# A change to a kernel

A Trainium2 kernel in raw Bass for eight cores. Each change is traced through the code before it is run; then its result is given, and at the end why.

## The inputs

From the reference program:

~~~python
kernel_name = 'mk_conv_preact_d2_conv_nchw2048_r2_bb03f7'
~~~

The reference program's inputs, by name, type and shape, before any split over the cores:

~~~text
x: float32 [4, 1024, 32, 32]
L0_conv_w_hw: float32 [32, 32, 1, 1]
L0_conv_b_hw: float32 [32]
L0_conv_gn_w: float32 [32]
L0_conv_gn_b: float32 [32]
L0_conv_w_b1: float32 [32, 32, 3, 3]
L0_conv_b_b1: float32 [32]
L0_conv_a_b1: float32 [1]
L0_conv_w_b2: float32 [32, 32, 3, 3]
L0_conv_b_b2: float32 [32]
L0_conv_a_b2: float32 [1]
L0_conv_w_cat: float32 [32, 64, 1, 1]
L0_conv_b_cat: float32 [32]
L1_conv_w_hw: float32 [32, 32, 1, 1]
L1_conv_b_hw: float32 [32]
L1_conv_gn_w: float32 [32]
L1_conv_gn_b: float32 [32]
L1_conv_w_b1: float32 [32, 32, 3, 3]
L1_conv_b_b1: float32 [32]
L1_conv_a_b1: float32 [1]
L1_conv_w_b2: float32 [32, 32, 3, 3]
L1_conv_b_b2: float32 [32]
L1_conv_a_b2: float32 [1]
L1_conv_w_cat: float32 [32, 64, 1, 1]
L1_conv_b_cat: float32 [32]
~~~

## The kernel

This version passes the check below. Parts that the changes do not touch are left out, as marked.

~~~python
from contextlib import ExitStack
import numpy as np
import concourse.bass as bass
from concourse import mybir
from concourse.alu_op_type import AluOpType as ALU
ACT = mybir.ActivationFunctionType
F32 = mybir.dt.float32
F16 = mybir.dt.float16
BF16 = mybir.dt.bfloat16
I32 = mybir.dt.int32
AX = mybir.AxisListType
CORES = 8
P = 128
B, CH, H, W = 4, 1024, 32, 32
CG = 32
G = P // CG
NPIX = H * W
TILES = B * CH // P // CORES
EPS = 1e-5
LAYERS = 2
LAST = LAYERS * TILES - 1
GX = 256
SHIFTS = (-1, 0, 1, 3)
PITCH = W + 2
LEAD = 2
SLOTS = H + 1
PADDED = LEAD + SLOTS * PITCH + 2
CONV_BASE = (0, -1)
CONV_DX = ((-1, 0, 1), (-2, 0, 2))
CONV_BLOCKS = ((0, 1, 2, None), (0, None, 1, 2))
HALF = NPIX // 2
HROWS = H // 2
VEC = ("b_hw", "gn_w", "gn_b", "b_b1", "b_b2", "b_cat", "a_b1", "a_b2")
NV = len(VEC)
C_CONV = NV
N_SMALL = C_CONV + 2 * 3 * CG
C_CATN = 0
C_CATT = 2 * P
N_CAT = 4 * P
REPS = 3
HLS = 3
class Inst:
    def __init__(self, n):
        self.n = n
    def __add__(self, d):
        return Inst(self.n + d)
    def __sub__(self, d):
        return Inst(self.n - d)
    @property
    def live(self):
        return 0 <= self.n <= LAST
    @property
    def layer(self):
        return self.n // TILES
    @property
    def parity(self):
        return self.n % 2
    @property
    def tile(self):
        return self.n % TILES
    @property
    def before(self):
        return Inst(self.n - TILES)
    @property
    def after(self):
        return Inst(self.n + TILES)
    def done(self, per=1):
        return (self.n + 1) * per
    @property
    def whole(self):
        return [(self.n + 1, slice(0, NPIX))]
    @property
    def parts(self):
        if self.n < LAST:
            return self.whole
        return [(self.n + 1 + i, slice(i * HALF, (i + 1) * HALF)) for i in range(2)]
def half(stage, i):
    def on_half(n):
        stage(n, n.parts[i:i + 1])
    return on_half
def run_steps(prologue, order, epilogue):
    ahead = set()
    for stage, n in prologue:
        stage(Inst(n))
        ahead.add((stage, n))
    for n in range(LAST):
        for stage, offset in order:
            if Inst(n + offset).live and (stage, n + offset) not in ahead:
                stage(Inst(n + offset))
    for stage, offset in epilogue:
        stage(Inst(LAST + offset))
def build(nc, x_in, par_in, hw_in, cat_in, out):
    with ExitStack() as ctx:
        def sb(name, shape, dt=F32):
            return ctx.enter_context(nc.sbuf_tensor(name, shape, dt))
        def psum(name, shape):
            return ctx.enter_context(nc.psum_tensor(name, shape, F32))
        sems = {}
        def sem(name):
            if name not in sems:
                sems[name] = ctx.enter_context(nc.semaphore(name))
            return sems[name]
# ... lines 103 to 112 left out
        def col(name, la, k=None):
            return single[name][:, la:la + 1] if k is None else pair[name][:, la, k:k + 1]
# ... lines 115 to 119 left out
        ones_all = sb("ones_all", [P, P])
# ... lines 121 to 138 left out
        rep = [sb(f"rep{i}", [P, G, 2, PADDED], F16) for i in range(REPS)]
# ... lines 140 to 153 left out
        SM = {}
        def sm(name, n, width=1):
            if name not in SM:
                SM[name] = (sum(w for _, w in SM.values()), width)
            at, w = SM[name]
            assert at + w <= 48
            return small[:, n.n % 4, at:at + w]
        keep = sb("keep", [P, TILES])
        mt = sb("mt", [P, TILES])
        zps = [psum(f"zps{k}", [P, NPIX]) for k in range(2)]
        wps = psum("wps", [P, NPIX])
        sps = psum("sps", [P, 512])
        hps = psum("hps", [P, 512])
        LARGEST, LARGEST_CAT, SHARES = slice(0, 2 * LAYERS), slice(4, 4 + LAYERS), slice(8, 8 + 2 * LAYERS)
        HW_OUT = slice(0, 2 * H)
        MEAN, VAR, LOGIT, KAPPA = slice(0, 1), slice(4, 5), slice(8, 9), slice(12, 13)
        MOMENTS = slice(VAR.start, VAR.start + 2)
        def weights_bank(n):
            return zps[0] if n.n == LAST else wps
        def sum_of(n):
            return pre[0] if n.n == LAST else wsum
        def share_bank(n):
            return sps if n.n == LAST else hps
        def img(ap):
            return ap.rearrange("p (h w) -> p h w", w=W)
        def need(eng, name, n, per=1):
            if n.live:
                eng.wait_ge(sem(name), n.done(per))
        def sum_x(n):
            return sm("mom", n, 2)[:, 0:1]
        def sum_sq(n):
            return sm("mom", n, 2)[:, 1:2]
        def need_sums(eng, n):
            if n.layer == 0:
                need(eng, "sx", n)
            else:
                need(eng, "xnew", n.before)
        COPIES = [(g, s) for s in range(len(SHIFTS)) for g in range(G)]
        FIRST_BLOCKS = G * (len(SHIFTS) - 1)
        def need_first_blocks(eng, n):
            eng.wait_ge(sem(f"rep{n.n % REPS}"), 16 * (n.n // REPS + 1) * FIRST_BLOCKS)
        def need_last_block(eng, n):
            eng.wait_ge(sem(f"rep_last{n.n % REPS}"), 16 * (n.n // REPS + 1) * G)
        def x_of(n):
            return xin[n.tile] if n.layer == 0 else xmid[n.tile]
        FIRST_HALVES = [(f"load0_{i}", slice(i * HALF, (i + 1) * HALF)) for i in range(2)]
        def need_x(eng, n):
            if n.layer == 0:
                for name in (s for s, _ in FIRST_HALVES) if n.n == 0 else (f"load{n.tile}",):
                    eng.wait_ge(sem(name), 16)
            else:
                need(eng, "xnew", n.before)
        def replicate(eng, n):
            need(eng, "l", n)
            need(eng, "z2", n - REPS)
            eng.wait_ge(sem("pads"), HLS + 2 * REPS)
            src, dst = hl[n.n % HLS], rep[n.n % REPS]
            for g, s in COPIES:
                shift = SHIFTS[s]
                r0 = max(0, shift - 1)
                r1 = min(H, H + shift)
                at = LEAD + (r0 - shift + 1) * PITCH
                size = (r1 - r0) * PITCH
                eng.dma_start(
                    dst[s * CG:(s + 1) * CG, g, :, at:at + size],
                    src[g * CG:(g + 1) * CG, :, r0 * PITCH:r0 * PITCH + size],
                ).then_inc(sem(f"rep_last{n.n % REPS}" if s == len(SHIFTS) - 1 else f"rep{n.n % REPS}"), 16)
        block = ctx.enter_context(nc.Block())
        @block.sync
        def _(sp):
            for half_sem, at in FIRST_HALVES:
                sp.dma_start(xin[0][:, at], x_in[0][:, at]).then_inc(sem(half_sem), 16)
            sp.dma_start(par[:], par_in).then_inc(sem("par"), 16)
            def load(n):
                sp.dma_start(xin[n.tile][:], x_in[n.tile]).then_inc(sem(f"load{n.tile}"), 16)
            def load_hw(n):
                sp.dma_start(w_hw[:], hw_in).then_inc(sem("w_hw"), 16)
            def load_cat(n):
                sp.dma_start(w_cat[:], cat_in).then_inc(sem("w_cat"), 16)
            def replicate_all(n):
                replicate(sp, n)
            def store(n):
                if n.layer == 1:
                    for i, (count, at) in enumerate(n.parts):
                        if n.n == LAST - 1:
                            sp.wait_ge(sem("fin_pool"), 1)
                        else:
                            sp.wait_ge(sem("fin"), count - TILES - (n.n == LAST))
                        sp.dma_start(out[n.tile][:, at], yout[n.tile][:, at]).then_inc(sem(f"store{n.tile}_{i}"), 16)
            run_steps([(load, 1), (load_hw, 0), (load, 2), (load_cat, 0), (load, 3), (replicate_all, 0), (replicate_all, 1)],
                      [(replicate_all, 2), (store, -2)],
                      [(store, -2), (store, -1), (store, 0)])
            for n in range(TILES, LAST + 1):
                for i, _ in enumerate(Inst(n).parts):
                    sp.wait_ge(sem(f"store{n % TILES}_{i}"), 16)
        @block.gpsimd
        def _(pool):
            g = nc.gpsimd
            chain = [0]
            def then(ins):
                chain[0] += 1
                ins.then_inc(sem("setup_pool"), 1)
                pool.wait_ge(sem("setup_pool"), chain[0])
            then(g.memset(ones_blk[:], 0.0))
            for i in range(G):
                at = slice(i * CG, (i + 1) * CG)
                g.memset(ones_blk[at, at], 1.0).then_inc(sem("blocks"), 1)
            pool.wait_ge(sem("blocks"), G)
            g.memset(ones_all[:], 1.0).then_inc(sem("ones_all"), 1)
            g.memset(nums[:, 0:1], -0.5)
            g.memset(nums[:, 1:2], 0.5)
# ... lines 265 to 272 left out
            for i in range(REPS):
                g.memset(rep[i][:, :, :, 0:head], 0.0).then_inc(sem("pads"), 1)
                g.memset(rep[i][:, :, :, tail:PADDED], 0.0).then_inc(sem("pads"), 1)
            def deviation(n):
                need(pool, "veps", n)
                g.tensor_tensor(sm("rs", n, 2), sm("veps", n, 2), nums[:, 0:2], ALU.pow).then_inc(sem("rs"), 1)
                need(pool, "rs", n)
                g.tensor_tensor(sm("nmr", n), sm("negm", n), sm("rs", n, 2)[:, 0:1], ALU.mult).then_inc(sem("nmr"), 1)
            def normalise(n):
                need(pool, "xnew", n - 4)
                need(pool, "wsum", n - 3)
                g.tensor_scalar(gx[n.n % 4][:], x_of(n)[:], sm("negm", n), sm("rs", n, 2)[:, 0:1],
                                ALU.add, ALU.mult).then_inc(sem("gx"), 1)
            def half_scale(n):
                g.tensor_tensor(sm("hr", n), sm("rs", n, 2)[:, 0:1], nums[:, 4:5], ALU.mult).then_inc(sem("hr"), 1)
            def low(n):
                need(pool, "gx", n)
                need(pool, "h", n)
                dst = hl[n.n % HLS][:, :, :].rearrange("p e (h w) -> p e h w", w=PITCH)
                g.tensor_tensor(dst[:, 1, :, 0:W], img(gx[n.n % 4][:]), dst[:, 0, :, 0:W],
                                ALU.subtract).then_inc(sem("l"), 1)
            def scale_blocks(n):
                pool.wait_ge(sem("bases"), 1)
                for la in range(LAYERS):
                    g.tensor_scalar(v12_blk[:, la], ones_blk[:], col("v12", la), 0.0, ALU.mult, ALU.add).then_inc(sem("v12_blk"), 1)
                    g.tensor_scalar(v12_hi[:, la], ones_blk[:], col("v12", la), 0.0, ALU.mult, ALU.add).then_inc(sem("v12_blk"), 1)
            def scale_bases(n):
                for la in range(LAYERS):
                    g.tensor_scalar(v_blk[:, la], ones_blk[:], col("v_base", la), 0.0, ALU.mult, ALU.add).then_inc(sem("v_blk"), 1)
            def gate_columns(n):
                need(pool, "thw", n)
                g.tensor_scalar(colp1[n.n % 4][:], thw[n.n % 4][:, H:2 * H], 1.0, 1.0, ALU.add,
                                ALU.mult).then_inc(sem("colp1"), 1)
                need(pool, "colp1", n)
                need(pool, "gate", n - 2)
                need(pool, "gx", n)
                need(pool, "pre_c", n - 2)
                cols = colp1[n.n % 4][:].unsqueeze(1).broadcast_to([P, H, W])
                g.tensor_tensor(img(gate1[n.parity][:]), img(gx[n.n % 4][:]), cols, ALU.mult).then_inc(sem("gate1"), 1)
            def gate_mean(n):
                need(pool, "gate", n)
                g.tensor_tensor(sm("negmu", n), sm("gsum", n), nums[:, 2:3], ALU.mult).then_inc(sem("negmu"), 1)
            def gate_rstd(n):
                need(pool, "sqg", n)
                g.tensor_tensor(sm("vg", n), sm("gsq", n), nums[:, 3:4], ALU.add).then_inc(sem("vg"), 1)
                need(pool, "vg", n)
                g.tensor_tensor(sm("rg", n), sm("vg", n), nums[:, 0:1], ALU.pow).then_inc(sem("rg"), 1)
                need(pool, "rg", n)
                if n.n == 0:
                    pool.wait_ge(sem("bases"), 1)
                g.tensor_tensor(sm("rwv", n), sm("rg", n), col("gn_w_v", n.layer), ALU.mult).then_inc(sem("rwv"), 1)
                g.tensor_tensor(sm("rw", n), sm("rg", n), col("gn_w_n", n.layer), ALU.mult).then_inc(sem("rw"), 1)
                need(pool, "rw", n)
                need(pool, "negmu", n)
                g.tensor_scalar(sm("shift", n), sm("rw", n), sm("negmu", n), vec["gn_b"][n.layer],
                                ALU.mult, ALU.add).then_inc(sem("shift"), 1)
            def totals(n):
                g.tensor_scalar(sm("cx", n), sm("negm", n), float(NPIX), sum_x(n),
                                ALU.mult, ALU.add).then_inc(sem("cx"), 1)
# ... lines 332 to 336 left out
                else:
                    slot = slice(n.tile, n.tile + 1)
                    pool.wait_ge(sem("keep"), n.tile + 1)
                    g.tensor_scalar(mt[:, slot], keep[:, slot], sm("negm", n), 0.5 / GX,
                                    ALU.subtract, ALU.mult).then_inc(sem("mty"), 1)
# ... lines 342 to 344 left out
                if n.n == 0:
                    pool.wait_ge(sem("weights"), 1)
                scales = pair["scale"][:, n.layer]
                g.tensor_tensor(sm("gs", n, 2), scales, sm("gsumx", n).broadcast_to([P, 2]), ALU.mult).then_inc(sem("gs"), 1)
            def final(n):
                pool.wait_ge(sem("mty"), n.tile + 1)
                need(pool, "xnew", n)
                y = yout[n.tile]
                g.tensor_scalar(y[:], y[:], 0.5 / GX, mt[:, n.tile:n.tile + 1], ALU.mult, ALU.add).then_inc(sem("fin_pool"), 1)
            run_steps([(deviation, 0), (normalise, 0), (half_scale, 0), (deviation, 1), (normalise, 1), (low, 1),
                       (half_scale, 1), (deviation, 2), (half_scale, 2), (normalise, 2), (low, 2), (gate_columns, 0),
                       (gate_columns, 1), (totals, 0), (gate_mean, 0), (scale_blocks, 0), (gate_rstd, 0), (scale_bases, 0)],
                      [(gate_mean, 0), (gate_columns, 1), (deviation, 2), (half_scale, 2), (normalise, 2), (low, 2),
                       (gate_rstd, 0), (totals, 1)],
                      [(gate_mean, 0), (gate_rstd, 0), (final, -1)])
        @block.scalar
        def _(act):
            a = nc.scalar
            act.wait_ge(sem("blocks"), G)
            group_mean = 1.0 / (CG * NPIX)
            for blk, value in ((mean_blk, group_mean), (var_blk, group_mean / GX ** 2), (half_blk, 0.5)):
                a.activation(blk[:], ones_blk[:], ACT.Identity, scale=value).then_inc(sem("scaled_blocks"), 1)
            def softmax_gn_b(n):
                act.wait_ge(sem("negbmax"), 1)
                for la in range(LAYERS):
                    a.activation(col("e11", la), vec["gn_b"][la], ACT.Exp, bias=col("negbmax", la)).then_inc(sem("e11"), 1)
                    a.activation(gnb_e[:, la], gnb_all[:, la], ACT.Exp, bias=col("negbmax", la),
                                 accum_out=col("e11sum", la)).then_inc(sem("e11"), 1)
            def scale_cat(n):
                act.wait_ge(sem("w_cat"), 16)
                act.wait_ge(sem("weights"), 1)
                for la in range(LAYERS):
                    for k in range(2):
                        at = C_CATT + k * P
                        a.activation(cat_t[:, la, k], w_cat[:, la, at:at + P], ACT.Identity,
                                     scale=col("unscale", la, k)).then_inc(sem("cat_t"), 1)
            def square_x(n):
                need_x(act, n)
                need(act, "sqx", n - 1)
# ... lines 384 to 391 left out
                a.activation(junk[0][:], x_of(n)[:], ACT.Square, bias=sm("negm", n),
                             accum_out=sum_sq(n)).then_inc(sem("sqx"), 1)
            def high(n):
                need(act, "nmr", n)
                if (n - HLS).live:
                    need_first_blocks(act, n - HLS)
                    need_last_block(act, n - HLS)
                need(act, "wgx", n - HLS)
                dst = hl[n.n % HLS][:, :, :].rearrange("p e (h w) -> p e h w", w=PITCH)
                a.activation(dst[:, 0, :, 0:W], img(x_of(n)[:]), ACT.Identity, bias=sm("nmr", n),
                             scale=sm("rs", n, 2)[:, 0:1]).then_inc(sem("h"), 1)
            def gate_input(n):
                need(act, "negm", n)
                need(act, "rows", n)
                need(act, "xs", n)
                need(act, "hw", n - 4)
                a.activation(hwin[n.n % 4][:], xs[n.n % 4][:], ACT.Identity, bias=sm("negm", n),
                             scale=1.0 / W).then_inc(sem("hwin"), 1)
            def gates(n):
                need(act, "hw", n)
                need(act, "hr", n)
                if n.n == 0:
                    act.wait_ge(sem("scaled_vec"), 1)
                a.activation(thw[n.n % 4][:], sps[:, HW_OUT], ACT.Tanh, bias=col("half_b_hw", n.layer),
                             scale=sm("hr", n)).then_inc(sem("thw"), 1)
            def square_gate(n):
                need(act, "negmu", n)
                need(act, "sqg", n - 1)
                a.activation(junk[1][:], gate[n.parity][:], ACT.Square, bias=sm("negmu", n),
                             accum_out=sm("gsq", n)).then_inc(sem("sqg"), 1)
            def slope_conv(n, k, parts):
                need(act, f"pre{k + 1}", n - 1)
                la = n.layer
                for count, at in parts:
                    act.wait_ge(sem(f"z{k + 1}"), count)
                    a.activation(slope[k][:, at], zps[k][:, at], ACT.Identity, bias=col("slope_b", la, k),
                                 scale=vec[f"a_b{k + 1}"][la]).then_inc(sem(f"slope{k + 1}"), 1)
            def slope1(n):
                slope_conv(n, 0, n.whole)
            def slope2(n, parts=None):
                slope_conv(n, 1, parts or n.parts)
            def exponent(n):
                need(act, "negmax", n)
                a.activation(sm("e", n), lrep[n.n % 4][:, 0:1], ACT.Exp, bias=sm("negmax", n)).then_inc(sem("exp"), 1)
                a.activation(eall[n.n % 4][:], lall[n.n % 4][:], ACT.Exp, bias=sm("negmax", n),
                             accum_out=sm("esum", n)).then_inc(sem("esum"), 1)
            def constant_terms(n):
                need(act, "rsum", n)
                a.activation(sm("x21", n), sm("e", n), ACT.Identity, scale=sm("rsum", n)).then_inc(sem("x21"), 1)
                need(act, "shift", n)
                need(act, "x21", n)
                a.activation(sm("c", n), sm("x21", n), ACT.Identity, bias=col("k0", n.layer),
                             scale=sm("shift", n)).then_inc(sem("c"), 1)
            def kappa(n):
                need(act, "kappa", n)
                a.activation(sm("kap", n), share_bank(n)[:, KAPPA], ACT.Identity).then_inc(sem("kap"), 1)
            def tanh_weights(n, parts=None):
                need(act, "kap", n)
                for count, at in parts or n.parts:
                    act.wait_ge(sem("w"), count)
                    w = weights_bank(n)[:, at]
                    a.activation(w, w, ACT.Tanh, bias=sm("kap", n),
                                 scale=col("half_tanh", n.layer)).then_inc(sem("tanhw"), 1)
            def final(n, parts=None):
                if n.layer == 1:
                    act.wait_ge(sem("mty"), n.tile + 1)
                    y = yout[n.tile]
                    for count, at in parts or n.parts:
                        act.wait_ge(sem("xnew"), count)
                        a.activation(y[:, at], y[:, at], ACT.Identity, bias=mt[:, n.tile:n.tile + 1], scale=0.5 / GX).then_inc(sem("fin"), 1)
            run_steps([(square_x, 0), (high, 0), (square_x, 1), (high, 1), (square_x, 2), (gate_input, 0), (gates, 0),
                       (softmax_gn_b, 0), (high, 2), (scale_cat, 0), (gate_input, 1), (gates, 1), (gate_input, 2),
                       (square_x, 3), (slope1, 0), (slope2, 0), (square_gate, 0)],
                      [(slope2, -1), (gates, 1), (square_gate, 0), (square_x, 2), (exponent, -1),
                       (slope1, 0), (constant_terms, -1), (final, -2), (high, 2), (kappa, -1), (tanh_weights, -1),
                       (gate_input, 2)],
                      [(slope2, -1), (square_gate, 0), (exponent, -1), (slope1, 0), (constant_terms, -1), (final, -2),
                       (half(slope2, 0), 0), (half(slope2, 1), 0), (exponent, 0), (constant_terms, 0),
                       (kappa, -1), (tanh_weights, -1), (kappa, 0), (half(tanh_weights, 0), 0),
                       (half(tanh_weights, 1), 0), (half(final, 0), 0), (half(final, 1), 0)])
        @block.vector
        def _(dve):
            v = nc.vector
            chain = [0]
            def then(ins):
                chain[0] += 1
                ins.then_inc(sem("setup_dve"), 1)
                dve.wait_ge(sem("setup_dve"), chain[0])
# ... lines 480 to 482 left out
            def vec_of(name):
                return par[:, :, VEC.index(name)]
            def largest_conv(la):
                def stage(n):
                    dve.wait_ge(sem("par"), 16)
                    for k in range(2):
                        at = C_CONV + k * 3 * CG
                        v.tensor_reduce(wmax[:, 2 * la + k:2 * la + k + 1], par[:, la, at:at + 3 * CG], AX.X, ALU.max,
                                        apply_absolute_value=True).then_inc(sem("wmax"), 1)
                return stage
            def largest_cat(n):
                dve.wait_ge(sem("w_cat"), 16)
                for la in range(LAYERS):
                    v.tensor_reduce(wmax[:, 2 * LAYERS + la:2 * LAYERS + la + 1], w_cat[:, la, C_CATN:C_CATN + 2 * P], AX.X,
                                    ALU.max, apply_absolute_value=True).then_inc(sem("wmax_cat"), 1)
            def setup_vectors(n):
                then(v.tensor_copy(gnb_rep[:], vec_of("gn_b").unsqueeze(2).broadcast_to([P, LAYERS, CG])))
                for la in range(LAYERS):
                    ins = v.transpose(gnb_all[:, la], gnb_rep[:, la])
                then(ins)
                v.tensor_reduce(single["negbmax"][:], gnb_all[:], AX.X, ALU.max, negate=True).then_inc(sem("negbmax"), 1)
                v.tensor_scalar(single["half_b_hw"][:], vec_of("b_hw"), 0.5, None, ALU.mult).then_inc(sem("scaled_vec"), 1)
                then(v.tensor_scalar(single["gn_w_n"][:], vec_of("gn_w"), float(NPIX) ** 0.5, None, ALU.mult))
            def power_of_two(bound, largest):
                then(v.tensor_scalar(bound, largest, 2.0 ** -20, None, ALU.max))
                then(v.tensor_scalar(bound.bitcast(I32), bound.bitcast(I32), 0x7F800000, None, ALU.bitwise_and))
            def setup_scales(n):
                dve.wait_ge(sem("largest"), 1)
                power_of_two(p2[:, 0:2 * LAYERS], wps[:, LARGEST])
                p2_conv = p2[:, 0:2 * LAYERS].rearrange("p (l k) -> p l k", k=2)
                v.tensor_scalar(unscale, p2_conv, 2.0 ** -14 / GX, None, ALU.mult)
                then(v.reciprocal(scale, p2_conv))
                then(v.tensor_scalar(scale, scale, 2.0 ** 14, None, ALU.mult))
                v.scalar_tensor_tensor(bias, b_conv, float(GX), scale, ALU.mult, ALU.mult)
            def setup_weights(n):
                for la in range(LAYERS):
                    for k in range(2):
                        at = C_CONV + k * 3 * CG
                        ins = v.tensor_scalar(wscaled[:, la, k, :], par[:, la, at:at + 3 * CG], col("scale", la, k), None,
                                              ALU.mult)
                then(ins)
                v.tensor_tensor(slope_b, bias, alpha, ALU.mult)
                whole = wscaled[:].rearrange("p l k x -> p (l k x)")
                hi, lo = (w[:].rearrange("p l k d o -> p (l k d o)") for w in (whi, wlo))
                then(v.tensor_copy(hi, whole))
                v.tensor_tensor(lo, whole, hi, ALU.subtract).then_inc(sem("weights"), 1)
            def setup_shares(n):
                dve.wait_ge(sem("e11"), 2 * LAYERS)
                then(v.reciprocal(single["x11"][:], single["e11sum"][:]))
                v.tensor_tensor(single["x11"][:], single["x11"][:], single["e11"][:], ALU.mult).then_inc(sem("x11"), 1)
                dve.wait_ge(sem("x11"), 1)
                v.tensor_tensor(single["k0"][:], single["x11"][:], vec_of("b_cat"), ALU.mult)
# ... lines 535 to 558 left out
            def setup_low_blocks(n):
                dve.wait_ge(sem("bases"), 1)
                dve.wait_ge(sem("v12_blk"), 2 * LAYERS)
                v.tensor_tensor(v12_lo[:], v12_blk[:], v12_hi[:], ALU.subtract).then_inc(sem("consts"), 1)
            def row_sums(n):
                if n.n == 0:
                    for i, (name, at) in enumerate(FIRST_HALVES):
                        dve.wait_ge(sem(name), 16)
                        ins = v.tensor_reduce(xs[0][:, i * HROWS:(i + 1) * HROWS], img(xin[0][:, at]), AX.X, ALU.add)
                else:
                    need_x(dve, n)
                    ins = v.tensor_reduce(xs[n.n % 4][:, 0:H], img(x_of(n)[:]), AX.X, ALU.add)
                ins.then_inc(sem("rows"), 1)
                if n.layer == 0:
                    need(dve, "rows", n)
                    v.tensor_reduce(sum_x(n), xs[n.n % 4][:, 0:H], AX.X, ALU.add).then_inc(sem("sx"), 1)
            def column_sums(n):
                v.tensor_reduce(xs[n.n % 4][:, H:2 * H], x_of(n)[:].rearrange("p (h w) -> p w h", w=W), AX.X,
                                ALU.add).then_inc(sem("xs"), 1)
            def pivot(n):
                need_sums(dve, n)
                first = x_of(n)[:, 0:1]
                v.tensor_scalar(sm("twice", n), first, 2.0, None, ALU.mult).then_inc(sem("twice"), 1)
                v.tensor_scalar(sm("around", n), first, -float(NPIX), sum_x(n), ALU.mult,
                                ALU.add).then_inc(sem("around"), 1)
            def mean(n):
                need(dve, "m", n)
                v.tensor_scalar(sm("negm", n), hps[:, MEAN], -1.0, None, ALU.mult).then_inc(sem("negm"), 1)
# ... lines 587 to 611 left out
                                       ALU.add).then_inc(sem("var_x"), 1)
                dve.wait_ge(sem("var_x"), n.tile + 1)
                v.tensor_scalar(sm("veps", n, 2), sm("var", n).broadcast_to([P, 2]), 0.0, 4 * EPS, ALU.max,
                                ALU.add).then_inc(sem("veps"), 1)
            def low(n):
                need(dve, "gx", n)
                need(dve, "h", n)
                dst = hl[n.n % HLS][:, :, :].rearrange("p e (h w) -> p e h w", w=PITCH)
                v.tensor_tensor(dst[:, 1, :, 0:W], img(gx[n.n % 4][:]), dst[:, 0, :, 0:W],
                                ALU.subtract).then_inc(sem("l"), 1)
            def prelu(n, k, parts):
                need(dve, "wsum" if k == 1 else "pre_c", n - 1)
                sums = sm("psum", n, 3)
                for count, at in parts:
                    i = k + count - n.done()
                    dve.wait_ge(sem(f"slope{k + 1}"), count)
                    v.scalar_tensor_tensor(pre[k][:, at], zps[k][:, at], col("bias", n.layer, k), slope[k][:, at],
                                           ALU.add, ALU.max, accum_out=sums[:, i:i + 1]).then_inc(sem(f"pre{k + 1}"), 1)
            def prelu1(n):
                prelu(n, 0, n.whole)
            def prelu2(n, parts=None):
                prelu(n, 1, parts or n.parts)
            def branch_sums(n):
                need(dve, "gs", n)
                need(dve, "pre1", n)
                need(dve, "pre2", n)
                v.tensor_tensor(sm("y", n, 2), sm("psum", n, 3)[:, 0:2], sm("gs", n, 2), ALU.add).then_inc(sem("y"), 1)
            def gate_rows(n):
                need(dve, "gate1", n)
                need(dve, "wsum", n - 2)
                need(dve, "sqg", n - 2)
                rows = thw[n.n % 4][:, 0:H].unsqueeze(2).broadcast_to([P, H, W])
                v.scalar_tensor_tensor(img(gate[n.parity][:]), rows, 1.0, img(gate1[n.parity][:]), ALU.add, ALU.mult,
                                       accum_out=sm("gsum", n)).then_inc(sem("gate"), 1)
            def logits(n):
                need(dve, "mx2", n)
                v.tensor_scalar(lrep[n.n % 4][:], share_bank(n)[:, LOGIT].broadcast_to([P, CG]), 1.0 / NPIX,
                                vec["b_cat"][n.layer], ALU.mult, ALU.add).then_inc(sem("logits"), 1)
                need(dve, "logits", n)
                v.transpose(lall[n.n % 4][:], lrep[n.n % 4][:]).then_inc(sem("lall"), 1)
                need(dve, "lall", n)
                v.tensor_reduce(sm("negmax", n), lall[n.n % 4][:], AX.X, ALU.max, negate=True).then_inc(sem("negmax"), 1)
            def softmax(n):
                need(dve, "esum", n)
                v.reciprocal(sm("rsum", n), sm("esum", n)).then_inc(sem("rsum"), 1)
                need(dve, "rsum", n)
                need(dve, "rwv", n)
                v.tensor_scalar(sm("u", n), sm("rsum", n), sm("rwv", n), sm("e", n), ALU.mult,
                                ALU.mult).then_inc(sem("u"), 1)
            def sum_second(n, parts=None):
                need(dve, "pre1", n)
                for count, at in parts or n.parts:
                    dve.wait_ge(sem("pre2"), count)
                    v.scalar_tensor_tensor(pre[1][:, at], pre[1][:, at], col("ratio", n.layer, 1), pre[0][:, at], ALU.mult,
                                           ALU.add).then_inc(sem("pre_c"), 1)
            def sum_gate(n, parts=None):
                need(dve, "u", n)
                need(dve, "gate", n)
                if n.n < LAST:
                    need(dve, "w", n - 1)
                for count, at in parts or n.parts:
                    dve.wait_ge(sem("pre_c"), count)
                    v.scalar_tensor_tensor(sum_of(n)[:, at], gate[n.parity][:, at], sm("u", n), pre[1][:, at], ALU.mult,
                                           ALU.add).then_inc(sem("wsum"), 1)
            def update(n, parts=None):
                need(dve, "q", n)
                if n.layer == 0:
                    need(dve, "tanhw", n)
                    v.scalar_tensor_tensor(xmid[n.tile][:], wps[:], sm("q", n), gx[n.n % 4][:], ALU.add, ALU.mult,
                                           accum_out=sum_x(n.after)).then_inc(sem("xnew"), 1)
                    return
                for count, at in parts or n.parts:
                    dve.wait_ge(sem("tanhw"), count)
                    v.scalar_tensor_tensor(yout[n.tile][:, at], weights_bank(n)[:, at], sm("q", n), gx[n.n % 4][:, at], ALU.add,
                                           ALU.mult).then_inc(sem("xnew"), 1)
            run_steps([(row_sums, 0), (pivot, 0), (moments, 0), (largest_conv(0), 0), (variance, 0), (largest_conv(1), 0),
                       (row_sums, 1), (pivot, 1), (low, 0), (moments, 1), (setup_scales, 0), (row_sums, 2), (variance, 1),
                       (setup_weights, 0), (mean, 2), (column_sums, 0), (setup_vectors, 0),
                       (variance, 2), (largest_cat, 0), (row_sums, 3), (setup_shares, 0), (column_sums, 1),
                       (column_sums, 2), (mean, 3), (gate_rows, 0), (prelu1, 0),
                       (setup_bases, 0), (variance, 3), (gate_rows, 1), (prelu2, 0), (setup_low_blocks, 0)],
                      [(prelu2, -1), (branch_sums, -1), (sum_second, -1), (logits, -1),
                       (row_sums, 2), (variance, 2), (softmax, -1), (sum_gate, -1), (prelu1, 0),
                       (column_sums, 2), (gate_rows, 1), (update, -1)],
                      [(prelu2, -1), (branch_sums, -1), (sum_second, -1), (logits, -1),
                       (softmax, -1), (sum_gate, -1), (prelu1, 0),
                       (half(prelu2, 0), 0), (branch_sums, 0), (half(prelu2, 1), 0), (half(sum_second, 0), 0),
                       (logits, 0), (half(sum_second, 1), 0), (softmax, 0), (half(sum_gate, 0), 0), (half(sum_gate, 1), 0),
                       (update, -1), (half(update, 0), 0), (half(update, 1), 0)])
        @block.tensor
        def _(pe):
            t = nc.tensor
            def warm_up(bank, times):
                def stage(n):
                    pe.wait_ge(sem("ones_all"), 1)
                    for _ in range(times):
                        t.matmul(bank[:, HALF:HALF + P], ones_all[:], ones_all[:], start=True, stop=True)
                return stage
            def setup_largest(n):
                pe.wait_ge(sem("ones_all"), 1)
                pe.wait_ge(sem("wmax"), 2 * LAYERS)
                t.matmul(wps[:, LARGEST], ones_all[:], wmax[:, 0:2 * LAYERS], start=True, stop=True).then_inc(sem("largest"), 1)
            def setup_shares(n):
                pe.wait_ge(sem("weights"), 1)
                pe.wait_ge(sem("wmax_cat"), LAYERS)
                t.matmul(wps[:, LARGEST_CAT], ones_all[:], wmax[:, 2 * LAYERS:3 * LAYERS], start=True, stop=True)
                pe.wait_ge(sem("x11"), 1)
                for la in range(LAYERS):
                    for k in range(2):
                        at, to = C_CATN + k * P, SHARES.start + 2 * la + k
                        ins = t.matmul(wps[:, to:to + 1], w_cat[:, la, at:at + P], col("x11", la), start=True, stop=True)
                ins.then_inc(sem("v12"), 1)
            def conv_part(n, k, half, d):
                la = n.layer
                if half == 0 and d == 0:
# ... lines 727 to 730 left out
                    if n.n == 0:
                        pe.wait_ge(sem("weights"), 1)
                    need(pe, f"pre{k + 1}", n - 1)
                row0 = CONV_BASE[k] + 1 + half * HROWS
# ... lines 735 to 746 left out
            PARTS = [(k, half, d) for k in range(2) for half in range(2) for d in range(3)]
            def conv(first, last):
                def stage(n):
                    for part in PARTS[first:last]:
                        conv_part(n, *part)
                return stage
            def mean_x2(n):
                need(pe, "y", n)
                if n.n == LAST:
# ... lines 756 to 767 left out
                ins.then_inc(sem("mx2"), 1)
            def mean_x(n):
                need_sums(pe, n)
                if n.n == 0:
                    pe.wait_ge(sem("scaled_blocks"), 2)
                need(pe, "veps", n - 1)
                t.matmul(hps[:, MEAN], mean_blk[:], sum_x(n), start=True, stop=True).then_inc(sem("m"), 1)
            def var_x(n):
                need(pe, "ssq" if n.n < 2 else "sqx", n)
                if n.layer == 0:
                    need(pe, "negm", n)
                    t.matmul(hps[:, VAR], var_blk[:], sum_sq(n), start=True, stop=True).then_inc(sem("var"), 1)
                    return
                need_sums(pe, n)
                need(pe, "logits", n - 3)
                t.matmul(hps[:, MOMENTS], var_blk[:], sm("mom", n, 2), start=True, stop=True).then_inc(sem("var"), 1)
            def hw_gates(n):
                need(pe, "hwin", n)
                need(pe, "thw", n - 1)
                if n.n == 0:
                    pe.wait_ge(sem("w_hw"), 16)
                t.matmul(sps[:, HW_OUT], w_hw[:, n.layer], hwin[n.n % 4][:],
                         start=True, stop=True).then_inc(sem("hw"), 1)
            def constants(n):
                if n.n == 0:
                    pe.wait_ge(sem("scaled_blocks"), 3)
                need(pe, "c", n)
                need(pe, "logits", n)
                need(pe, "veps", n + 3 if (n + 3).live else Inst(LAST))
                t.matmul(share_bank(n)[:, KAPPA], half_blk[:], sm("c", n), start=True, stop=True).then_inc(sem("kappa"), 1)
            def weights_gx(n):
                if n.n == 0:
                    pe.wait_ge(sem("consts"), 1)
# ... lines 801 to 808 left out
                ins.then_inc(sem("wgx"), 1)
            def weights(n, parts=None):
                if n.n == 0:
                    pe.wait_ge(sem("v_blk"), LAYERS)
                for count, part in parts or n.parts:
                    pe.wait_ge(sem("wsum"), count)
                    for at in (slice(0, HALF), slice(HALF, NPIX)) if part == slice(0, NPIX) else (part,):
                        ins = t.matmul(weights_bank(n)[:, at], v_blk[:, n.layer], sum_of(n)[:, at], start=False, stop=True)
                    ins.then_inc(sem("w"), 1)
            first, second, third, fourth, fifth = conv(0, 2), conv(2, 4), conv(4, 6), conv(6, 8), conv(8, 12)
            run_steps([(mean_x, 0), (var_x, 0), (setup_largest, 0), (mean_x, 1), (warm_up(zps[1], 8), 0), (var_x, 1),
                       (warm_up(zps[1], 5), 0), (mean_x, 2), (warm_up(zps[1], 12), 0), (var_x, 2),
                       (warm_up(zps[1], 3), 0), (hw_gates, 0), (warm_up(zps[1], 16), 0), (first, 0),
                       (second, 0), (mean_x, 3), (hw_gates, 1), (third, 0), (fourth, 0), (setup_shares, 0), (var_x, 3),
                       (fifth, 0),
                       (warm_up(wps, 4), 0)],
                      [(first, 0), (hw_gates, 1), (second, 0), (mean_x2, -1), (third, 0),
                       (var_x, 2), (weights_gx, -1), (fourth, 0), (constants, -1), (weights, -1),
                       (fifth, 0)],
                      [(conv(0, 6), 0), (mean_x2, -1), (conv(6, 12), 0), (weights_gx, -1), (mean_x2, 0),
                       (constants, -1), (weights, -1), (weights_gx, 0), (constants, 0),
                       (half(weights, 0), 0), (half(weights, 1), 0)])
def pack(w_hw, b_hw, gn_w, gn_b, w_b1, b_b1, a_b1, w_b2, b_b2, a_b2, w_cat, b_cat):
    small, hw, cat = (np.zeros((P, size), np.float32) for size in (N_SMALL, P, N_CAT))
    for i, a in enumerate((b_hw, gn_w, gn_b, b_b1, b_b2, b_cat)):
        small[:, i] = np.tile(a, G)
    small[:, 6], small[:, 7] = a_b1[0], a_b2[0]
    for k, w in enumerate((w_b1, w_b2)):
        taps = w.transpose(2, 1, 3, 0)
        for s, row in enumerate(CONV_BLOCKS[k]):
            if row is not None:
                at = C_CONV + k * 3 * CG
                small[s * CG:(s + 1) * CG, at:at + 3 * CG] = taps[row].reshape(CG, 3 * CG)
    for g in range(G):
        rows = slice(g * CG, (g + 1) * CG)
        def put(into, at, m):
            into[rows, at + g * CG:at + (g + 1) * CG] = m
        put(hw, 0, w_hw[:, :, 0, 0].T)
        for k in range(2):
            half = w_cat[:, k * CG:(k + 1) * CG, 0, 0]
            put(cat, C_CATN + k * P, half)
            put(cat, C_CATT + k * P, half.T)
    return small, hw, cat
NAMES = ("w_hw", "b_hw", "gn_w", "gn_b", "w_b1", "b_b1", "a_b1", "w_b2", "b_b2", "a_b2", "w_cat", "b_cat")
def kernel(**inputs):
# ... lines 854 to 859 left out
    x_in = nc.dram_tensor("x_in", x.shape[1:], F32, kind="ExternalInput").ap()
    given = [nc.dram_tensor(name, a.shape, F32, kind="ExternalInput").ap() for name, a in params.items()]
    out = nc.dram_tensor("out", x.shape[1:], F32, kind="ExternalOutput").ap()
# ... lines 863 to 867 left out
~~~

## The check

Each version is built for the chip and then run in the instruction-level simulator with its race detector on. The run must end, and the outputs must be finite and agree with the reference within bounds. A version can fail by a data race, a semaphore race, a deadlock, NaN or inf, wrong values, a read of memory that it has not written, or a refusal by the build. The simulator fills memory that was never written with NaN and refuses most reads of bytes that still belong to an earlier tile.

## Change 1, to the kernel above

~~~diff
--- before.py
+++ after.py
@@ -189,6 +189,9 @@
             else:
                 need(eng, "xnew", n.before)
         COPIES = [(g, s) for s in range(len(SHIFTS)) for g in range(G)]
+        FIRST_ON_SP = [(0, 0), (1, 0), (2, 0), (3, 0), (0, 1), (1, 1), (0, 3), (1, 3)]
+        FIRST_ON_ACT = [(0, 2), (1, 2), (2, 2), (3, 2), (2, 1), (3, 1)]
+        LAST_ON_ACT = [(2, 3), (3, 3)]
         FIRST_BLOCKS = G * (len(SHIFTS) - 1)
         def need_first_blocks(eng, n):
             eng.wait_ge(sem(f"rep{n.n % REPS}"), 16 * (n.n // REPS + 1) * FIRST_BLOCKS)
@@ -203,12 +206,12 @@
                     eng.wait_ge(sem(name), 16)
             else:
                 need(eng, "xnew", n.before)
-        def replicate(eng, n):
+        def replicate(eng, n, copies=None):
             need(eng, "l", n)
             need(eng, "z2", n - REPS)
             eng.wait_ge(sem("pads"), HLS + 2 * REPS)
             src, dst = hl[n.n % HLS], rep[n.n % REPS]
-            for g, s in COPIES:
+            for g, s in copies or COPIES:
                 shift = SHIFTS[s]
                 r0 = max(0, shift - 1)
                 r1 = min(H, H + shift)
@@ -231,7 +234,7 @@
             def load_cat(n):
                 sp.dma_start(w_cat[:], cat_in).then_inc(sem("w_cat"), 16)
             def replicate_all(n):
-                replicate(sp, n)
+                replicate(sp, n, FIRST_ON_SP if n.n == 0 else COPIES)
             def store(n):
                 if n.layer == 1:
                     for i, (count, at) in enumerate(n.parts):
@@ -240,7 +243,7 @@
                         else:
                             sp.wait_ge(sem("fin"), count - TILES - (n.n == LAST))
                         sp.dma_start(out[n.tile][:, at], yout[n.tile][:, at]).then_inc(sem(f"store{n.tile}_{i}"), 16)
-            run_steps([(load, 1), (load_hw, 0), (load, 2), (load_cat, 0), (load, 3), (replicate_all, 0), (replicate_all, 1)],
+            run_steps([(load, 1), (load_hw, 0), (load, 2), (load_cat, 0), (replicate_all, 0), (load, 3), (replicate_all, 1)],
                       [(replicate_all, 2), (store, -2)],
                       [(store, -2), (store, -1), (store, 0)])
             for n in range(TILES, LAST + 1):
@@ -306,7 +309,7 @@
                 need(pool, "colp1", n)
                 need(pool, "gate", n - 2)
                 need(pool, "gx", n)
-                need(pool, "pre_c", n - 2)
+                need(pool, "pre_c", n - 1)
                 cols = colp1[n.n % 4][:].unsqueeze(1).broadcast_to([P, H, W])
                 g.tensor_tensor(img(gate1[n.parity][:]), img(gx[n.n % 4][:]), cols, ALU.mult).then_inc(sem("gate1"), 1)
             def gate_mean(n):
@@ -352,11 +355,12 @@
                 y = yout[n.tile]
                 g.tensor_scalar(y[:], y[:], 0.5 / GX, mt[:, n.tile:n.tile + 1], ALU.mult, ALU.add).then_inc(sem("fin_pool"), 1)
             run_steps([(deviation, 0), (normalise, 0), (half_scale, 0), (deviation, 1), (normalise, 1), (low, 1),
-                       (half_scale, 1), (deviation, 2), (half_scale, 2), (normalise, 2), (low, 2), (gate_columns, 0),
-                       (gate_columns, 1), (totals, 0), (gate_mean, 0), (scale_blocks, 0), (gate_rstd, 0), (scale_bases, 0)],
-                      [(gate_mean, 0), (gate_columns, 1), (deviation, 2), (half_scale, 2), (normalise, 2), (low, 2),
-                       (gate_rstd, 0), (totals, 1)],
-                      [(gate_mean, 0), (gate_rstd, 0), (final, -1)])
+                       (half_scale, 1), (gate_columns, 0), (totals, 0), (deviation, 2), (half_scale, 2), (normalise, 2),
+                       (low, 2), (gate_mean, 0), (scale_blocks, 0), (gate_rstd, 0), (scale_bases, 0)],
+                      [(gate_mean, -1), (gate_rstd, -1), (gate_columns, 0), (deviation, 2), (half_scale, 2), (normalise, 2),
+                       (low, 2), (totals, 0)],
+                      [(gate_mean, -1), (gate_rstd, -1), (gate_columns, 0), (totals, 0), (gate_mean, 0), (gate_rstd, 0),
+                       (final, -1)])
         @block.scalar
         def _(act):
             a = nc.scalar
@@ -426,6 +430,10 @@
                     act.wait_ge(sem(f"z{k + 1}"), count)
                     a.activation(slope[k][:, at], zps[k][:, at], ACT.Identity, bias=col("slope_b", la, k),
                                  scale=vec[f"a_b{k + 1}"][la]).then_inc(sem(f"slope{k + 1}"), 1)
+            def replicate_first(n):
+                replicate(act, n, FIRST_ON_ACT)
+            def replicate_last(n):
+                replicate(act, n, LAST_ON_ACT)
             def slope1(n):
                 slope_conv(n, 0, n.whole)
             def slope2(n, parts=None):
@@ -459,15 +467,16 @@
                     for count, at in parts or n.parts:
                         act.wait_ge(sem("xnew"), count)
                         a.activation(y[:, at], y[:, at], ACT.Identity, bias=mt[:, n.tile:n.tile + 1], scale=0.5 / GX).then_inc(sem("fin"), 1)
-            run_steps([(square_x, 0), (high, 0), (square_x, 1), (high, 1), (square_x, 2), (gate_input, 0), (gates, 0),
-                       (softmax_gn_b, 0), (high, 2), (scale_cat, 0), (gate_input, 1), (gates, 1), (gate_input, 2),
-                       (square_x, 3), (slope1, 0), (slope2, 0), (square_gate, 0)],
-                      [(slope2, -1), (gates, 1), (square_gate, 0), (square_x, 2), (exponent, -1),
+            run_steps([(square_x, 0), (high, 0), (square_x, 1), (replicate_first, 0), (high, 1), (replicate_last, 0),
+                       (gate_input, 0), (gates, 0), (softmax_gn_b, 0), (scale_cat, 0), (square_x, 2), (slope1, 0),
+                       (high, 2), (square_x, 3), (slope2, 0), (gate_input, 1), (square_gate, 0), (gates, 1),
+                       (exponent, 0)],
+                      [(slope2, -1), (square_gate, -1), (gates, 0), (square_x, 2), (exponent, -1),
                        (slope1, 0), (constant_terms, -1), (final, -2), (high, 2), (kappa, -1), (tanh_weights, -1),
-                       (gate_input, 2)],
-                      [(slope2, -1), (square_gate, 0), (exponent, -1), (slope1, 0), (constant_terms, -1), (final, -2),
-                       (half(slope2, 0), 0), (half(slope2, 1), 0), (exponent, 0), (constant_terms, 0),
-                       (kappa, -1), (tanh_weights, -1), (kappa, 0), (half(tanh_weights, 0), 0),
+                       (gate_input, 1)],
+                      [(slope2, -1), (square_gate, -1), (gates, 0), (exponent, -1), (slope1, 0), (constant_terms, -1),
+                       (final, -2), (square_gate, 0), (half(slope2, 0), 0), (half(slope2, 1), 0), (exponent, 0),
+                       (constant_terms, 0), (kappa, -1), (tanh_weights, -1), (kappa, 0), (half(tanh_weights, 0), 0),
                        (half(tanh_weights, 1), 0), (half(final, 0), 0), (half(final, 1), 0)])
         @block.vector
         def _(dve):
@@ -685,16 +694,16 @@
                     v.scalar_tensor_tensor(yout[n.tile][:, at], weights_bank(n)[:, at], sm("q", n), gx[n.n % 4][:, at], ALU.add,
                                            ALU.mult).then_inc(sem("xnew"), 1)
             run_steps([(row_sums, 0), (pivot, 0), (moments, 0), (largest_conv(0), 0), (variance, 0), (largest_conv(1), 0),
-                       (row_sums, 1), (pivot, 1), (low, 0), (moments, 1), (setup_scales, 0), (row_sums, 2), (variance, 1),
-                       (setup_weights, 0), (mean, 2), (column_sums, 0), (setup_vectors, 0),
-                       (variance, 2), (largest_cat, 0), (row_sums, 3), (setup_shares, 0), (column_sums, 1),
-                       (column_sums, 2), (mean, 3), (gate_rows, 0), (prelu1, 0),
-                       (setup_bases, 0), (variance, 3), (gate_rows, 1), (prelu2, 0), (setup_low_blocks, 0)],
+                       (row_sums, 1), (pivot, 1), (low, 0), (moments, 1), (setup_scales, 0), (variance, 1),
+                       (setup_weights, 0), (column_sums, 0), (setup_vectors, 0), (row_sums, 2), (largest_cat, 0), (mean, 2),
+                       (setup_shares, 0), (row_sums, 3), (variance, 2), (gate_rows, 0), (prelu1, 0), (mean, 3),
+                       (setup_bases, 0), (column_sums, 1), (prelu2, 0), (variance, 3), (branch_sums, 0),
+                       (sum_second, 0), (setup_low_blocks, 0)],
                       [(prelu2, -1), (branch_sums, -1), (sum_second, -1), (logits, -1),
                        (row_sums, 2), (variance, 2), (softmax, -1), (sum_gate, -1), (prelu1, 0),
-                       (column_sums, 2), (gate_rows, 1), (update, -1)],
+                       (column_sums, 1), (gate_rows, 0), (update, -1)],
                       [(prelu2, -1), (branch_sums, -1), (sum_second, -1), (logits, -1),
-                       (softmax, -1), (sum_gate, -1), (prelu1, 0),
+                       (softmax, -1), (sum_gate, -1), (prelu1, 0), (gate_rows, 0),
                        (half(prelu2, 0), 0), (branch_sums, 0), (half(prelu2, 1), 0), (half(sum_second, 0), 0),
                        (logits, 0), (half(sum_second, 1), 0), (softmax, 0), (half(sum_gate, 0), 0), (half(sum_gate, 1), 0),
                        (update, -1), (half(update, 0), 0), (half(update, 1), 0)])
@@ -706,6 +715,13 @@
                     pe.wait_ge(sem("ones_all"), 1)
                     for _ in range(times):
                         t.matmul(bank[:, HALF:HALF + P], ones_all[:], ones_all[:], start=True, stop=True)
+                return stage
+            def warm_with_copies(bank, copies, times):
+                def stage(n):
+                    for count in copies:
+                        pe.wait_ge(sem("rep0"), 16 * count)
+                        for _ in range(times):
+                            t.matmul(bank[:, HALF:HALF + P], ones_all[:], ones_all[:], start=True, stop=True)
                 return stage
             def setup_largest(n):
                 pe.wait_ge(sem("ones_all"), 1)
@@ -817,16 +833,14 @@
                     ins.then_inc(sem("w"), 1)
             first, second, third, fourth, fifth = conv(0, 2), conv(2, 4), conv(4, 6), conv(6, 8), conv(8, 12)
             run_steps([(mean_x, 0), (var_x, 0), (setup_largest, 0), (mean_x, 1), (warm_up(zps[1], 8), 0), (var_x, 1),
-                       (warm_up(zps[1], 5), 0), (mean_x, 2), (warm_up(zps[1], 12), 0), (var_x, 2),
-                       (warm_up(zps[1], 3), 0), (hw_gates, 0), (warm_up(zps[1], 16), 0), (first, 0),
-                       (second, 0), (mean_x, 3), (hw_gates, 1), (third, 0), (fourth, 0), (setup_shares, 0), (var_x, 3),
-                       (fifth, 0),
-                       (warm_up(wps, 4), 0)],
-                      [(first, 0), (hw_gates, 1), (second, 0), (mean_x2, -1), (third, 0),
+                       (warm_up(zps[1], 26), 0), (hw_gates, 0), (warm_with_copies(zps[1], (9, 10, 11), 3), 0), (first, 0),
+                       (second, 0), (mean_x, 2), (third, 0), (var_x, 2), (fourth, 0), (setup_shares, 0), (mean_x, 3),
+                       (fifth, 0), (var_x, 3), (first, 1), (second, 1), (hw_gates, 1), (mean_x2, 0)],
+                      [(first, 0), (hw_gates, 0), (second, 0), (mean_x2, -1), (third, 0),
                        (var_x, 2), (weights_gx, -1), (fourth, 0), (constants, -1), (weights, -1),
                        (fifth, 0)],
-                      [(conv(0, 6), 0), (mean_x2, -1), (conv(6, 12), 0), (weights_gx, -1), (mean_x2, 0),
-                       (constants, -1), (weights, -1), (weights_gx, 0), (constants, 0),
+                      [(conv(0, 2), 0), (hw_gates, 0), (conv(2, 6), 0), (mean_x2, -1), (conv(6, 12), 0), (weights_gx, -1),
+                       (mean_x2, 0), (constants, -1), (weights, -1), (weights_gx, 0), (constants, 0),
                        (half(weights, 0), 0), (half(weights, 1), 0)])
 def pack(w_hw, b_hw, gn_w, gn_b, w_b1, b_b1, a_b1, w_b2, b_b2, a_b2, w_cat, b_cat):
     small, hw, cat = (np.zeros((P, size), np.float32) for size in (N_SMALL, P, N_CAT))
~~~

### Trace

1. Hunks in order.
 - Three copy lists: SP gets 8 copies of instance 0, ACT gets 6 then 2. Touches `hl[0]`, `rep[0]`, `rep0`, `rep_last0`.
 - `replicate` gets a `copies` argument; `replicate_all` on SP uses it for n=0.
 - SP: `(load, 3)` moves behind `(replicate_all, 0)`.
 - Pool: `gate_columns` waits `pre_c` of n-1; `gate_mean`, `gate_rstd`, `gate_columns` and `totals` run one trip later; the epilogue gains the missing ones.
 - ACT: two replicate stages; prologue reordered; `square_gate`, `gates`, `gate_input` shift by one; `exponent 0` moves to the prologue.
 - DVE: prologue reordered, `branch_sums 0` and `sum_second 0` added there; `column_sums` and `gate_rows` shift by one.
 - PE: `warm_with_copies` waits on `rep0` and writes `zps[1]`; `first 1`, `second 1` and `mean_x2 0` move to the prologue; `hw_gates` shifts by one.

2. Do the lists cover all 16 copies once? For s=0, SP has g 0..3. For s=1, SP has 0,1 and ACT has 2,3. For s=2, ACT has 0..3. For s=3, SP has 0,1 and ACT has 2,3. That is complete. Copies with s<3 increment `rep0`: 6 on SP and 6 on ACT, total 12*16 = 192. `rep_last0` gets 4*16 = 64. The full waits in `need_first_blocks` (192) and `need_last_block` (64) match. Each copy writes its own partitions s*32.. and its own g, so writes are disjoint across the two queues. Both queues wait for `l` of 0 and for `pads` at 9. Both DMAs are plain, legal from SP and ACT.

3. Is every stage issued exactly once? B*CH/P/CORES = 4, so LAST = 7. Pool trip 0 issues nothing new. Trip 1 gives `gate_columns 1`, `deviation 3`, `half_scale 3`, `normalise 3`, `low 3`, `totals 1`. Trip 6 gives `gate_mean 5`, `gate_rstd 5`, `gate_columns 6`, `totals 6`. The epilogue gives 6 and 7 of the rest. ACT: `exponent 0` is ahead, so trip 1 skips it; `square_gate` 6 and 7 and `gates 7` are in the epilogue. DVE `gate_rows 7` is in the epilogue; `column_sums 7` falls in trip 6. PE `hw_gates 7` is in the epilogue, and `mean_x2 0` is skipped in trip 1. All counts hold.

4. Does the prologue deadlock? PE `first 0` needs `weights`, set by DVE after `variance 1`, which needs `var` 1 issued earlier on PE. ACT `gates 0` needs `hw` 0, whose input needs `column_sums 0`, ahead of `mean 2` on DVE. DVE `setup_shares` needs `e11`, which ACT issues after `gates 0`. ACT `square_x 2` follows. `slope1 0` needs z1, complete after `third` on PE, before `var_x 2`. PE `mean_x 3` needs `veps` 2, from DVE `variance 2`, ahead of `mean 3`. PE `var_x 3` needs `sqx` 3, which ACT issues before `slope2 0`. `hw_gates 1` needs `gate_input 1`, after `slope2 0`, whose z2 comes from `fifth 0`. `mean_x2 0` needs `y` 0, from DVE after `variance 3`. ACT's last prologue stage, `exponent 0`, needs `negmax` 0, DVE's first work in trip 1, which waits for nothing behind that exponent. No printed wait closes a cycle.

5. A middle trip, n=3. PE `hw_gates 3` needs `hwin` 3, issued by ACT at the end of trip 2 after `column_sums 3` of DVE trip 2. ACT then runs `slope2 2`, `square_gate 2`, `gates 3`, `square_x 5`, `exponent 2`. Pool `gate_rstd 2` needs `sqg` 2, then gives `rwv` for `softmax 2`. Pool `gate_columns 3` needs `pre_c` 2, which DVE issues before `logits 2`. In the last round, `gate_columns 7` needs `pre_c` >= 7 and `gate_rows 7` stands ahead of `prelu2`. It drains.

6. PSUM banks. `hps` is one bank. Can `mean_x2 0` write while DVE reads `hps[:, VAR]` for instance 3? `need(pe, "y", n)` closes that: `branch_sums 0` is behind `variance 3` in DVE's FIFO. In the epilogue `hw_gates 7` writes `sps` and ACT reads it in `gates 7`. `mean_x2 7` waits for `y` 7, behind `gate_rows 7`, which needs `gate1` 7 and so `thw` 7. That is ordered as well.

7. Slots. `totals n` now reads `sum_x(n)` one trip later, while `update(n)` writes `sum_x(n.after)` into the same slot, n % 4. `branch_sums n` waits `gs` n from the end of `totals n`, and `update n` follows it on DVE. Ordered. `gate1[n.parity]` keeps its `gate` n-2 wait.

8. Next, `pe.wait_ge(sem("rep0"), 16 * count)` with count 9, 10, 11, that is 144, 160, 176. Which increments meet 144? Twelve DMAs add to `rep0`, six per queue, and nothing makes one wait for another's completion. The Trainium skill, "DMA: Bandwidth & Descriptors", says completion is not FIFO even per issuing engine, and that DMAs sharing one semaphore can fill each other's count engine by engine. So 144 can come from any nine copies, or from parts of all twelve. The same holds for 160 and 176. Only 192 has a unique set.

9. Does anything make those partial waits unambiguous? The two issuers meet only at `l` and `pads`, before any copy. ACT's six go out back to back in `replicate_first`, and SP's six have no wait between them. The warm-up matmuls read only `ones_all`, so the values do not depend on which copies landed. `first 0` then needs its blocks; `conv_part` is partly left out, but the helper waits for 192. So the data is safe, yet the waits themselves can be met by different increments. The base kernel avoids just this: `rep_last` is split from `rep`, loads have one semaphore per tile, and `load0_0`/`load0_1` are separate, so no printed DMA wait uses a partial total of concurrent transfers.

10. Remaining places: moved waits in `moments`, `square_x`, `totals`, `variance`, `setup_bases`, `mean_x2` and `weights_gx` are partly left out and are not guessed at. `warm_with_copies` writes columns 512..639 of `zps[1]` with start=True, before `fourth 0` on the same PE queue; `ones_all` is waited for by earlier stages. Legal.

11. Weighing: copies, order, slots and banks close. What stands is the partial-count wait on `rep0`, present on every schedule, and met before the first convolution. The forecast is a semaphore race there; the doubt is whether a wait that guards no data is reported.

Verdict before the run: it fails with a semaphore race (chance of passing: 14 in 100).

### Result

The version failed with a semaphore race.

~~~text
SemaphoreRace: PE (I-1413) waits for semaphore $109 rep0 >= 144, which can be met by SP (I-61) (incremented it to 16), Activation (I-556) (incremented it to 32), SP (I-62) (incremented it to 48), Activation (I-557) (incremented it to 64), SP (I-63) (incremented it to 80), Activation (I-558) (incremented it to 96), SP (I-64) (incremented it to 112), Activation (I-559) (incremented it to 128), SP (I-65) (incremented it to 144) and also by Activation (I-557) (incremented it to 64), SP (I-63) (incremented it to 80), Activation (I-558) (incremented it to 96), SP (I-64) (incremented it to 112), Activation (I-559) (incremented it to 128), SP (I-65) (incremented it to 144), Activation (I-560) (incremented it to 160), SP (I-66) (incremented it to 176), Activation (I-561) (incremented it to 192): on hardware the wait may pass after either.
~~~

## Trying a fix

Steps 8 and 9 found this. `warm_with_copies` is PE (I-1413): its 144 is met by nine of the twelve copies of SP (I-61 to I-66) and Activation (I-556 to I-561). Its 160 and 176 have the same slip; only the full 192 names one set of copies.

~~~diff
--- before.py
+++ after.py
@@ -834,5 +834,5 @@
             first, second, third, fourth, fifth = conv(0, 2), conv(2, 4), conv(4, 6), conv(6, 8), conv(8, 12)
             run_steps([(mean_x, 0), (var_x, 0), (setup_largest, 0), (mean_x, 1), (warm_up(zps[1], 8), 0), (var_x, 1),
-                       (warm_up(zps[1], 26), 0), (hw_gates, 0), (warm_with_copies(zps[1], (9, 10, 11), 3), 0), (first, 0),
+                       (warm_up(zps[1], 26), 0), (hw_gates, 0), (warm_with_copies(zps[1], (FIRST_BLOCKS,), 9), 0), (first, 0),
                        (second, 0), (mean_x, 2), (third, 0), (var_x, 2), (fourth, 0), (setup_shares, 0), (mean_x, 3),
                        (fifth, 0), (var_x, 3), (first, 1), (second, 1), (hw_gates, 1), (mean_x2, 0)],
~~~

The wait becomes 16 * 12 = 192, met only when all twelve copies have landed. The next increments of `rep0` come from instance 3, behind `z2` of 0, which PE signals later. The nine warm-up matmuls stay before `first 0`. No new cycle arises, since neither issuer of the copies waits for a later PE stage. The remaining doubt is a fault in the reordered schedule or a left-out line that this race hid. Chance of passing: 80 in 100.

The patched version passed the check.

The run confirms that a full-total wait on `rep0` removes the race and that the rest of the change passes in the simulator; the patched version was not run on a chip. It cures the fault. It gives up the three-step pacing: all nine matmuls now come after the last of the twelve copies. One way to keep a pacing is a separate semaphore for each paced copy or group of copies, waited for in full, with `need_first_blocks` and the increment in `replicate` adjusted.

## Why change 1 failed

The message names two sets of increments that can each meet the wait for 144. An increment that a wait did not count is safe when it is ordered after the wait, or after the increments that the wait counted. Here three of the twelve copies are left uncounted and are ordered after neither, and that is a semaphore race whatever the wait guards. Before the change, the printed waits on `rep0` asked only for full totals.

A chip would likely not be harmed: the guarded matmuls read only `ones_all`, and `need_first_blocks` still asked for all 192. The wait before the convolution lies in left-out lines of `conv_part`; not run on a chip.

The trace in hindsight. Step 8 decided it, and step 9 rightly added that no data hangs on those waits. The result settles the doubt in step 11: a wait that guards no data is still reported. The failing run does not settle deadlock freedom in steps 4 and 5. The patched version keeps that stage order and passes, which supports those steps in the simulator. Step 9 took the wait before the convolution from the helper, because `conv_part` is partly left out.

To carry over. When a change adds a wait on a DMA semaphore, compare its value with the sum of all increments that can have been made or be in flight by then. A partial total over copies that nothing orders is a semaphore race even if it only paces work and guards no data. One queue does not order them either: the second set in the message leaves out SP (I-61) and SP (I-62) but counts SP (I-63) to SP (I-66).
